# GpSimd start-up: an elementwise power over the layer-norm scratch tiles, ahead of the `zeros_up` signal

A Trainium2 kernel in raw Bass, reviewed for correctness before it was run.

## The reference

~~~python
import numpy as np
import jax
import jax.numpy as jnp
def _softmax(x, axis=-1):
    return jax.nn.softmax(x, axis=axis)
def _gelu(x):
    return jax.nn.gelu(x, approximate=True)
def _silu(x):
    return jax.nn.silu(x)
def _sigmoid(x):
    return jax.nn.sigmoid(x)
def _layernorm(x, axis=-1, eps=1e-05):
    m = jnp.mean(x, axis=axis, keepdims=True)
    v = jnp.var(x, axis=axis, keepdims=True)
    return (x - m) / jnp.sqrt(v + eps)
def _scatter_add(tgt, idx, src, axis=0):
    return tgt.at[idx].add(src)
def _segment_sum(src, seg, n):
    return jax.ops.segment_sum(src, seg, n)
kernel_name = 'mk_macaron_d2_jaxref_r8_ff5736'
def setup_inputs(seed: int=0):
    np.random.seed(seed)
    _w = jnp.asarray
    def _L0_attn_setup():
        import jax, jax.numpy as jnp
        import numpy as np
        from math import sqrt
        N_HEAD = 16
        W_SCALE = 0.02
        def _reference_tuple_inner(x, W_dq, W_uq, W_dkv, W_uk, W_uv, W_o):
            B, T, C = x.shape
            nh = N_HEAD
            hs = C // nh
            n_kvl = W_dkv.shape[0]
            k_eff = (W_dq.T @ W_uq.T @ W_uk).reshape(nh, hs, n_kvl)
            v_eff = jnp.transpose((W_uv.T @ W_o.T).reshape(n_kvl, nh, hs), (1, 0, 2))
            c_kv = x @ W_dkv.T
            q = x @ W_dq.T @ W_uq.T
            q = q.reshape(B, T, nh, hs)
            q_lat = jnp.einsum('bqhd,hdl->bhql', q, k_eff)
            attn = jnp.einsum('bhql,bkl->bhqk', q_lat, c_kv) / sqrt(hs)
            causal = jnp.tril(jnp.ones((T, T), dtype=bool))
            attn = jnp.where(causal[None, None], attn, -jnp.inf)
            attn = jax.nn.softmax(attn, axis=-1)
            y_lat = jnp.einsum('bhqk,bkl->bhql', attn, c_kv)
            y = jnp.einsum('bhql,hld->bqhd', y_lat, v_eff).reshape(B, T, C)
            return (y, c_kv)
        key = jax.random.key(seed)
        ks = jax.random.split(key, 7)
        B, T, C = (2, 256, 128)
        QL, KVL = (64, 64)
        return {'x': jax.random.normal(ks[0], (B, T, C), dtype=jnp.float32), 'W_dq': jax.random.normal(ks[1], (QL, C), dtype=jnp.float32) * W_SCALE, 'W_uq': jax.random.normal(ks[2], (C, QL), dtype=jnp.float32) * W_SCALE, 'W_dkv': jax.random.normal(ks[3], (KVL, C), dtype=jnp.float32) * W_SCALE, 'W_uk': jax.random.normal(ks[4], (C, KVL), dtype=jnp.float32) * W_SCALE, 'W_uv': jax.random.normal(ks[5], (C, KVL), dtype=jnp.float32) * W_SCALE, 'W_o': jax.random.normal(ks[6], (C, C), dtype=jnp.float32) * W_SCALE}
    _L0_attn_in = _L0_attn_setup()
    def _L0_ffn_setup():
        import jax, jax.numpy as jnp
        import numpy as np
        B, L, M = (4, 256, 128)
        G, E = (8, 8)
        CAP_FACTOR = 2.0
        def _ffn_size(m, widening=8.0):
            f = int(widening * m) * 2 // 3
            return f + (8 - f) % 8
        H = _ffn_size(M)
        def _gating_top2(logits, C):
            Gd, Sd, Ed = logits.shape
            raw = jax.nn.softmax(logits, axis=-1)
            idx1 = jnp.argmax(raw, axis=-1)
            m1 = jax.nn.one_hot(idx1, Ed, dtype=logits.dtype)
            gate1 = jnp.sum(raw * m1, axis=-1)
            rest = raw * (1.0 - m1)
            idx2 = jnp.argmax(rest, axis=-1)
            m2 = jax.nn.one_hot(idx2, Ed, dtype=logits.dtype)
            gate2 = jnp.sum(rest * m2, axis=-1)
            p1 = jnp.cumsum(m1, axis=-2) - m1
            m1 = m1 * (p1 < C).astype(m1.dtype)
            p1 = jnp.sum(p1 * m1, axis=-1)
            m1_flat = jnp.sum(m1, axis=-1)
            m1_count = jnp.sum(m1, axis=-2)
            p2 = jnp.cumsum(m2, axis=-2) - m2 + m1_count[:, None, :]
            m2 = m2 * (p2 < C).astype(m2.dtype)
            p2 = jnp.sum(p2 * m2, axis=-1)
            m2_flat = jnp.sum(m2, axis=-1)
            gate1 = gate1 * m1_flat
            gate2 = gate2 * m2_flat
            c1 = (gate1[..., None] * jax.nn.one_hot(idx1, Ed, dtype=jnp.float32))[..., None] * jax.nn.one_hot(p1.astype(jnp.int32), C, dtype=jnp.float32)[:, :, None, :]
            c2 = (gate2[..., None] * jax.nn.one_hot(idx2, Ed, dtype=jnp.float32))[..., None] * jax.nn.one_hot(p2.astype(jnp.int32), C, dtype=jnp.float32)[:, :, None, :]
            combine = (c1 + c2).astype(logits.dtype)
            dispatch = (combine != 0).astype(logits.dtype)
            return (dispatch, combine)
        key = jax.random.key(seed)
        k0, k1, k2, k3, k4 = jax.random.split(key, 5)
        return {'inputs': jax.random.normal(k0, (B, L, M), jnp.float32), 'router_w': jax.random.normal(k1, (M, E), jnp.float32) * 0.02, 'w0_kernel': jax.random.normal(k2, (E, M, H), jnp.float32) * 0.02, 'w1_kernel': jax.random.normal(k3, (E, M, H), jnp.float32) * 0.02, 'wo_kernel': jax.random.normal(k4, (E, H, M), jnp.float32) * 0.02}
    _L0_ffn_in = _L0_ffn_setup()
    def _L1_attn_setup():
        import jax, jax.numpy as jnp
        import numpy as np
        N_HEADS = 16
        key = jax.random.key(seed)
        k_x, k_q, k_k, k_v, k_o = jax.random.split(key, 5)
        N, S, D = (8, 512, 128)
        scale = 0.02
        return {'x': jax.random.normal(k_x, (N, S, D), dtype=jnp.float32), 'Wq': jax.random.normal(k_q, (D, D), dtype=jnp.float32) * scale, 'Wk': jax.random.normal(k_k, (D, D), dtype=jnp.float32) * scale, 'Wv': jax.random.normal(k_v, (D, D), dtype=jnp.float32) * scale, 'Wo': jax.random.normal(k_o, (D, D), dtype=jnp.float32) * scale, 'bo': jnp.zeros((D,), dtype=jnp.float32)}
    _L1_attn_in = _L1_attn_setup()
    def _L1_ffn_setup():
        import jax, jax.numpy as jnp
        import numpy as np
        B, T, C = (2, 64, 128)
        I = 512
        E = 8
        K = 2
        key = jax.random.key(seed)
        ks = jax.random.split(key, 8)
        s = 0.02
        return {'x': jax.random.normal(ks[0], (B, T, C), jnp.float32), 'Wr1': jax.random.normal(ks[1], (C, C // 4), jnp.float32) * s, 'br1': jnp.zeros((C // 4,), jnp.float32), 'Wr2': jax.random.normal(ks[2], (C // 4, E), jnp.float32) * s, 'br2': jnp.zeros((E,), jnp.float32), 'Ws1': jax.random.normal(ks[3], (C, I), jnp.float32) * s, 'bs1': jnp.zeros((I,), jnp.float32), 'Ws2': jax.random.normal(ks[4], (I, C), jnp.float32) * s, 'bs2': jnp.zeros((C,), jnp.float32), 'We1': jax.random.normal(ks[5], (E, C, I), jnp.float32) * s, 'be1': jnp.zeros((E, I), jnp.float32), 'We2': jax.random.normal(ks[6], (E, I, C), jnp.float32) * s, 'be2': jnp.zeros((E, C), jnp.float32)}
    _L1_ffn_in = _L1_ffn_setup()
    _d = {'L0_attn_x': _L0_attn_in['x'], 'L0_attn_W_dq': _L0_attn_in['W_dq'], 'L0_attn_W_uq': _L0_attn_in['W_uq'], 'L0_attn_W_dkv': _L0_attn_in['W_dkv'], 'L0_attn_W_uk': _L0_attn_in['W_uk'], 'L0_attn_W_uv': _L0_attn_in['W_uv'], 'L0_attn_W_o': _L0_attn_in['W_o'], 'L0_ffn_router_w': _L0_ffn_in['router_w'], 'L0_ffn_w0_kernel': _L0_ffn_in['w0_kernel'], 'L0_ffn_w1_kernel': _L0_ffn_in['w1_kernel'], 'L0_ffn_wo_kernel': _L0_ffn_in['wo_kernel'], 'L1_attn_Wq': _L1_attn_in['Wq'], 'L1_attn_Wk': _L1_attn_in['Wk'], 'L1_attn_Wv': _L1_attn_in['Wv'], 'L1_attn_Wo': _L1_attn_in['Wo'], 'L1_attn_bo': _L1_attn_in['bo'], 'L1_ffn_Wr1': _L1_ffn_in['Wr1'], 'L1_ffn_br1': _L1_ffn_in['br1'], 'L1_ffn_Wr2': _L1_ffn_in['Wr2'], 'L1_ffn_br2': _L1_ffn_in['br2'], 'L1_ffn_Ws1': _L1_ffn_in['Ws1'], 'L1_ffn_bs1': _L1_ffn_in['bs1'], 'L1_ffn_Ws2': _L1_ffn_in['Ws2'], 'L1_ffn_bs2': _L1_ffn_in['bs2'], 'L1_ffn_We1': _L1_ffn_in['We1'], 'L1_ffn_be1': _L1_ffn_in['be1'], 'L1_ffn_We2': _L1_ffn_in['We2'], 'L1_ffn_be2': _L1_ffn_in['be2']}
    _x0 = _d['L0_attn_x']
    _d['L0_attn_x'] = jax.random.normal(jax.random.fold_in(jax.random.key(seed), 1), (4, 512, 128), dtype=_x0.dtype)
    del _x0
    return _d
def reference(L0_attn_x, L0_attn_W_dq, L0_attn_W_uq, L0_attn_W_dkv, L0_attn_W_uk, L0_attn_W_uv, L0_attn_W_o, L0_ffn_router_w, L0_ffn_w0_kernel, L0_ffn_w1_kernel, L0_ffn_wo_kernel, L1_attn_Wq, L1_attn_Wk, L1_attn_Wv, L1_attn_Wo, L1_attn_bo, L1_ffn_Wr1, L1_ffn_br1, L1_ffn_Wr2, L1_ffn_br2, L1_ffn_Ws1, L1_ffn_bs1, L1_ffn_Ws2, L1_ffn_bs2, L1_ffn_We1, L1_ffn_be1, L1_ffn_We2, L1_ffn_be2):
    def _L0_attn_ref(x, W_dq, W_uq, W_dkv, W_uk, W_uv, W_o):
        import jax, jax.numpy as jnp
        import numpy as np
        from math import sqrt
        N_HEAD = 16
        W_SCALE = 0.02
        def _reference_tuple_inner(x, W_dq, W_uq, W_dkv, W_uk, W_uv, W_o):
            B, T, C = x.shape
            nh = N_HEAD
            hs = C // nh
            n_kvl = W_dkv.shape[0]
            k_eff = (W_dq.T @ W_uq.T @ W_uk).reshape(nh, hs, n_kvl)
            v_eff = jnp.transpose((W_uv.T @ W_o.T).reshape(n_kvl, nh, hs), (1, 0, 2))
            c_kv = x @ W_dkv.T
            q = x @ W_dq.T @ W_uq.T
            q = q.reshape(B, T, nh, hs)
            q_lat = jnp.einsum('bqhd,hdl->bhql', q, k_eff)
            attn = jnp.einsum('bhql,bkl->bhqk', q_lat, c_kv) / sqrt(hs)
            causal = jnp.tril(jnp.ones((T, T), dtype=bool))
            attn = jnp.where(causal[None, None], attn, -jnp.inf)
            attn = jax.nn.softmax(attn, axis=-1)
            y_lat = jnp.einsum('bhqk,bkl->bhql', attn, c_kv)
            y = jnp.einsum('bhql,hld->bqhd', y_lat, v_eff).reshape(B, T, C)
            return (y, c_kv)
        return _reference_tuple_inner(x, W_dq, W_uq, W_dkv, W_uk, W_uv, W_o)[0]
    def _L0_ffn_ref(inputs, router_w, w0_kernel, w1_kernel, wo_kernel):
        import jax, jax.numpy as jnp
        import numpy as np
        B, L, M = (4, 256, 128)
        G, E = (8, 8)
        CAP_FACTOR = 2.0
        def _ffn_size(m, widening=8.0):
            f = int(widening * m) * 2 // 3
            return f + (8 - f) % 8
        H = _ffn_size(M)
        def _gating_top2(logits, C):
            Gd, Sd, Ed = logits.shape
            raw = jax.nn.softmax(logits, axis=-1)
            idx1 = jnp.argmax(raw, axis=-1)
            m1 = jax.nn.one_hot(idx1, Ed, dtype=logits.dtype)
            gate1 = jnp.sum(raw * m1, axis=-1)
            rest = raw * (1.0 - m1)
            idx2 = jnp.argmax(rest, axis=-1)
            m2 = jax.nn.one_hot(idx2, Ed, dtype=logits.dtype)
            gate2 = jnp.sum(rest * m2, axis=-1)
            p1 = jnp.cumsum(m1, axis=-2) - m1
            m1 = m1 * (p1 < C).astype(m1.dtype)
            p1 = jnp.sum(p1 * m1, axis=-1)
            m1_flat = jnp.sum(m1, axis=-1)
            m1_count = jnp.sum(m1, axis=-2)
            p2 = jnp.cumsum(m2, axis=-2) - m2 + m1_count[:, None, :]
            m2 = m2 * (p2 < C).astype(m2.dtype)
            p2 = jnp.sum(p2 * m2, axis=-1)
            m2_flat = jnp.sum(m2, axis=-1)
            gate1 = gate1 * m1_flat
            gate2 = gate2 * m2_flat
            c1 = (gate1[..., None] * jax.nn.one_hot(idx1, Ed, dtype=jnp.float32))[..., None] * jax.nn.one_hot(p1.astype(jnp.int32), C, dtype=jnp.float32)[:, :, None, :]
            c2 = (gate2[..., None] * jax.nn.one_hot(idx2, Ed, dtype=jnp.float32))[..., None] * jax.nn.one_hot(p2.astype(jnp.int32), C, dtype=jnp.float32)[:, :, None, :]
            combine = (c1 + c2).astype(logits.dtype)
            dispatch = (combine != 0).astype(logits.dtype)
            return (dispatch, combine)
        Bb, Ll, Mm = inputs.shape
        S = Bb * Ll // G
        x = inputs.reshape(G, S, Mm)
        logits = jnp.einsum('GSM,ME->GSE', x, router_w)
        cap = int(CAP_FACTOR * S / E)
        C = (cap + 3) // 4 * 4
        dispatch, combine = _gating_top2(logits, C)
        expert_inputs = jnp.einsum('GSEC,GSM->EGCM', dispatch, x)
        layer_w0 = jnp.einsum('EGCM,EMH->EGCH', expert_inputs, w0_kernel)
        layer_w1 = jnp.einsum('EGCM,EMH->EGCH', expert_inputs, w1_kernel)
        hidden = jax.nn.gelu(layer_w0, approximate=True) * layer_w1
        expert_outputs = jnp.einsum('EGCH,EHM->EGCM', hidden, wo_kernel)
        out = jnp.einsum('EGCM,GSEC->GSM', expert_outputs, combine)
        return out.reshape(Bb, Ll, Mm)
    def _L1_attn_ref(x, Wq, Wk, Wv, Wo, bo):
        import jax, jax.numpy as jnp
        import numpy as np
        N_HEADS = 16
        N, S, D = x.shape
        H = N_HEADS
        hd = D // H
        q = (x @ Wq.T).reshape(N, S, H, hd).transpose(0, 2, 1, 3)
        k = (x @ Wk.T).reshape(N, S, H, hd).transpose(0, 2, 1, 3)
        v = (x @ Wv.T).reshape(N, S, H, hd).transpose(0, 2, 1, 3)
        att = jnp.einsum('nqhd,nkhd->nhqk', q, k)
        att = jax.nn.softmax(att / jnp.sqrt(jnp.asarray(hd, x.dtype)), axis=3)
        out = jnp.einsum('nhqk,nkhd->nqhd', att, v).reshape(N, S, D)
        return out @ Wo.T + bo
    def _L1_ffn_ref(x, Wr1, br1, Wr2, br2, Ws1, bs1, Ws2, bs2, We1, be1, We2, be2):
        import jax, jax.numpy as jnp
        import numpy as np
        B, T, C = (2, 64, 128)
        I = 512
        E = 8
        K = 2
        Bb, Tt, Cc = x.shape
        xf = x.reshape(-1, Cc)
        logits = jax.nn.relu(xf @ Wr1 + br1) @ Wr2 + br2
        gates = jax.nn.softmax(logits, axis=-1)
        tg, ti = jax.lax.top_k(gates, K)
        tg = jax.nn.softmax(tg / K, axis=-1)
        out = jax.nn.silu(xf @ Ws1 + bs1) @ Ws2 + bs2
        for e in range(E):
            h = jax.nn.silu(xf @ We1[e] + be1[e]) @ We2[e] + be2[e]
            w = jnp.sum(tg * (ti == e), axis=-1)
            out = out + w[:, None] * h
        return out.reshape(Bb, Tt, Cc)
    x = L0_attn_x
    x = x + 0.5 * _L0_ffn_ref(_layernorm(x, axis=-1), L0_ffn_router_w, L0_ffn_w0_kernel, L0_ffn_w1_kernel, L0_ffn_wo_kernel)
    x = x + _L0_attn_ref(_layernorm(x, axis=-1), L0_attn_W_dq, L0_attn_W_uq, L0_attn_W_dkv, L0_attn_W_uk, L0_attn_W_uv, L0_attn_W_o)
    x = x + 0.5 * _L0_ffn_ref(_layernorm(x, axis=-1), L0_ffn_router_w, L0_ffn_w0_kernel, L0_ffn_w1_kernel, L0_ffn_wo_kernel)
    x = x + 0.5 * _L1_ffn_ref(_layernorm(x, axis=-1), L1_ffn_Wr1, L1_ffn_br1, L1_ffn_Wr2, L1_ffn_br2, L1_ffn_Ws1, L1_ffn_bs1, L1_ffn_Ws2, L1_ffn_bs2, L1_ffn_We1, L1_ffn_be1, L1_ffn_We2, L1_ffn_be2)
    x = x + _L1_attn_ref(_layernorm(x, axis=-1), L1_attn_Wq, L1_attn_Wk, L1_attn_Wv, L1_attn_Wo, L1_attn_bo)
    x = x + 0.5 * _L1_ffn_ref(_layernorm(x, axis=-1), L1_ffn_Wr1, L1_ffn_br1, L1_ffn_Wr2, L1_ffn_br2, L1_ffn_Ws1, L1_ffn_bs1, L1_ffn_Ws2, L1_ffn_bs2, L1_ffn_We1, L1_ffn_be1, L1_ffn_We2, L1_ffn_be2)
    return x
_drawn_inputs = setup_inputs
def setup_inputs(seed=0):
    import zlib
    import numpy as np
    out = dict(_drawn_inputs(seed))
    spreads = {'L1_attn_bo': (0.0, 0.497),
     'L1_ffn_br1': (0.0, 2.0),
     'L1_ffn_br2': (0.0, 0.284),
     'L1_ffn_bs1': (0.0, 2.0),
     'L1_ffn_bs2': (0.0, 0.518),
     'L1_ffn_be1': (0.0, 2.0),
     'L1_ffn_be2': (0.0, 0.617)}
    factors = {'L0_attn_W_dq': 8.0,
     'L0_attn_W_uq': 8.0,
     'L0_attn_W_dkv': 8.0,
     'L0_attn_W_uk': 8.0,
     'L0_attn_W_uv': 8.0,
     'L0_attn_W_o': 8.0,
     'L0_ffn_router_w': 8.0,
     'L0_ffn_w0_kernel': 8.0,
     'L0_ffn_w1_kernel': 8.0,
     'L0_ffn_wo_kernel': 8.0,
     'L1_attn_Wq': 8.0,
     'L1_attn_Wk': 8.0,
     'L1_attn_Wv': 4.587,
     'L1_attn_Wo': 4.513,
     'L1_ffn_Wr1': 8.0,
     'L1_ffn_Wr2': 4.004,
     'L1_ffn_Ws1': 5.98,
     'L1_ffn_Ws2': 3.199,
     'L1_ffn_We1': 8.0,
     'L1_ffn_We2': 3.265}
    for name, (base, spread) in spreads.items():
        noise = np.random.default_rng([zlib.crc32(name.encode()), seed]).standard_normal(out[name].shape)
        drawn = base * np.exp(spread * noise) if base else spread * noise
        out[name] = jnp.asarray(drawn.astype(out[name].dtype))
    for name, factor in factors.items():
        out[name] = (out[name] * factor).astype(out[name].dtype)
    return out
~~~

## The kernel before

This version passed the check below.

Parts that the change does not touch are left out, as marked.

~~~python
from contextlib import ExitStack
import concourse.bass as bass
from concourse import mybir
F32 = mybir.dt.float32
F32R = mybir.dt.float32r
F16 = mybir.dt.float16
U32 = mybir.dt.uint32
I32 = mybir.dt.int32
BF16 = mybir.dt.bfloat16
ALU = mybir.AluOpType
ACT = mybir.ActivationFunctionType
AX = mybir.AxisListType.X
P = 128
BATCH, SEQ, C = 4, 512, 128
TOK = BATCH * SEQ
TILES = TOK // P
QT = SEQ // P
BLOCKS = TOK // 512
EPS = 1e-5
G, E = 8, 8
GTOK = TOK // G
CAP = (int(2.0 * GTOK / E) + 3) // 4 * 4
HID0 = 688
HCH = -(-HID0 // P)
HP = 8 * -(-HID0 // (8 * HCH))
HSZ = [min(HP, HID0 - HP * c) for c in range(HCH)]
SLOTS = E * CAP
SPLITS0 = HCH // 2
SPLIT_AT = {HCH - SPLITS0 + k: slice(2 * HP * k, min(2 * HP * (k + 1), HID0)) for k in range(SPLITS0)}
OUT0 = [2, 3, 4, 7]
DOWN0 = [4, 7]
TURN = [2, 4]
RING0 = 4
EP = SLOTS // P
HID1 = 512
ICH = HID1 // P
E1 = E + 1
RH = C // 4
RING = 8
POOL_HEADS = 4
TOP = 2
STATIC = E
SLOTS1 = 256
SPARE = TOP * TOK // SLOTS1 - 1
ROWS1 = SLOTS1 // P
X_RING = 4
TABLE = (STATIC + SPARE) * SLOTS1 // P
UNITS1 = BLOCKS + STATIC + SPARE
TILE_ORDER = [0, 1] + [v for n in range(6) for v in (STATIC + 2 * n, STATIC + 2 * n + 1, 2 + n)] + list(range(STATIC + 12, STATIC + SPARE))
FIRST_SPARE = BLOCKS + TILE_ORDER.index(STATIC)
# ... lines 51 to 58 left out
POOL_UNITS = BLOCKS
OH_CHUNK = 8
SPARE_RING = 4
GROUPS1 = 8
NH = 16
HD = C // NH
KVL = 64
QUADS = NH // 4
UNITS = BATCH * QUADS
SCALE = float(HD) ** -0.5
NEG = -1e30
MROW = 3 * HD
MAXIMA = [(r, blocks) for r in range(4) for blocks in ((QT - 2, 0), (QT - 1,), (1,))]
NMAX = len(MAXIMA)
MAX_FIRST = [0, 2, 3, 5, 6, 8, 9, 10]
MAX_SECOND = {0: 1, 2: 4, 4: 7, 7: 11}
WEIGH = [(kt, q, q + (SEQ - P * kt) // 2) for kt in range(QT) for q in (P * kt, P * kt + (SEQ - P * kt) // 2)][:5]
WEIGH_LAST = [(QT - 2, SEQ - P, SEQ), (QT - 1, SEQ - P, SEQ)]
VW = 32
F1_LOADS = 6
EARLY = 4 * SLOTS // HID1
SPLIT_ORDER = [("up", e) for e in range(EARLY)] + [("router", 0), ("up", E)] + [("up", e) for e in range(EARLY, E)] + \
              [("down", E)] + [("down", e) for e in range(E)]
FIRST_DOWN = SPLIT_ORDER.index(("down", E))
SPLITS = len(SPLIT_ORDER)
CONST_PARTS = [("ident", P), ("upper", P), ("zeros", SEQ - P), ("mask_qk", P), ("mask_kq", P), ("rev", E),
# ... lines 85 to 87 left out
CONST_AT = {}
CONST_N = 0
# ... lines 90 to 135 left out
def program(nc, a, const, out):
    ctx = ExitStack()
    with ctx:
        where = {}
        def sb(name, shape, dt=F32):
            where[name] = -(-nc.sbuf_base // 32) * 32
            return ctx.enter_context(nc.sbuf_tensor(name, shape, dt))
        def over(name, under, skip, shape, dt):
            return nc.alloc_sbuf_tensor_at(name, shape, dt, offset=where[under] + skip)
        def sem(name):
            return ctx.enter_context(nc.semaphore(name))
        def sems(phase, names):
            return {n: sem(f"{phase}_{n}") for n in names.split()}
        K = sb("consts", [P, CONST_N])
# ... lines 150 to 152 left out
        IDENT, IOTA = const_part("ident"), const_part("iota")
        REV = const_part("rev")
        CAUSAL = K[:, CONST_AT["zeros"][0]:CONST_AT["mask_qk"][1]]
        Q_LO, K_LO, K_ONE = const_part("q_lo"), const_part("k_lo"), const_part("k_one")
# ... lines 157 to 161 left out
        X = sb("X", [P, TILES, C])
        normed = sb("normed", [P, 2 * TOK])
        XN = normed[:, 0:TOK].rearrange("p (t c) -> p t c", t=TILES)
        XT = normed[:, TOK:2 * TOK]
        XTH = over("xt_high", "normed", 4 * TOK, [P, TOK], F32R)
        unused = sb("unused", [1, 1])
        stats = sb("stats", [P, TILES, 6])
        mv = sb("mv", [P, TILES, 2])
        std = sb("std", [P, TILES])
        rstd = sb("rstd", [P, TILES])
        def te(name, dt=F32):
            return sb(name, [P, TILES, E], dt)
# ... lines 174 to 190 left out
        XNH = over("xn_high", "cmb", 0, [P, TILES, C], F32R)
        XNL = over("xn_low", "normed", 0, [P, TILES, C], F32R)
        XTL = over("xt_low", "cmb", 0, [P, TOK], F32R)
# ... lines 194 to 250 left out
        xn_d = nc.dram_tensor("xn_d", (TOK, C), F32).ap()
        y_d = nc.dram_tensor("y_d", ((STATIC + SPARE) * SLOTS1, C), F32).ap()
# ... lines 253 to 286 left out
        heads_d = nc.dram_tensor("heads_d", (BATCH, NH, SEQ, HD), F32).ap()
        orec = sb("orec", [P, 16])
        otmp = sb("otmp", [P, 16, HD])
        prepared = [(uqT, KVL, C), (woT0, C, C), (wq_rep[:, :, 0:3, :], C, C), (mqT, C, C), (keffT, KVL, C), (veff, KVL, C),
                    (wk_rep[:, :, 0:3, :], C, C), (wv[:, :], C, C)] + \
                   [(wqkv[:, C * n:C * n + C], C, C) for n in range(3)] + \
                   [(woT1[:, :], C, C), (be1c[:, :, :].rearrange("p e c -> p (e c)"), P, E1 * ICH), (be2c[:, :], P, E1)]
        repeated = (2, 6)
        pairs = [ctx.enter_context(nc.psum_tensor(f"banks{n}", [P, 2, 512], F32)) for n in range(4)]
        B = [pairs[n // 2][:, n % 2, :] for n in range(8)]
        DISP_H, DISP_L = (B[5], B[6]), (B[7], B[2])
        pvs = [B[n][:, 0:NH * HD].rearrange("p (q d) -> p q d", q=NH) for n in range(2)]
        def experts_of(bank, at, n):
            return bank[:, at:at + n * E].rearrange("p (t e) -> p t e", e=E)
        logits1 = experts_of(B[4], 0, TILES)
        ranks = experts_of(B[4], TILES * E, TILES + 1)
        table = B[4][:, (2 * TILES + 1) * E:(2 * TILES + 1) * E + TABLE]
        slot = experts_of(B[4], (2 * TILES + 1) * E + TABLE, TILES)
        gates_p, key_p = [experts_of(B[5], n * TILES * E, TILES) for n in range(2)]
        m12_p = experts_of(B[5], 2 * TILES * E, PAIRS1)
        m1_p, m2_p = [experts_of(B[5], n * TILES * E, TILES) for n in (2, 3)]
        b_p, a_p = [B[5][:, n * PAIRS1:(n + 1) * PAIRS1] for n in range(2)]
        token_p = B[5][:, 2 * PAIRS1:2 * PAIRS1 + TILES]
        at = 2 * PAIRS1 + TILES
        b_up, a_up = [B[5][:, at + n * PAIRS1:at + (n + 1) * PAIRS1].bitcast(U32) for n in range(2)]
        pos_p = B[5][:, at + 2 * PAIRS1:at + 3 * PAIRS1]
        pre_p = B[4][:, (3 * TILES + 1) * E + TABLE:(3 * TILES + 1) * E + TABLE + E * E].rearrange("p (e f) -> p e f", f=E)
        from_p = B[4][:, (3 * TILES + 1) * E + TABLE + E * E:(3 * TILES + 1) * E + TABLE + E * E + E]
        x_in, ident_in, const_in, aw_in, f0_in, f1_in, consts_up, zeros_up, x_out = [
            sem(n) for n in "x_in ident_in const_in aw_in f0_in f1_in consts_up zeros_up x_out".split()]
        vec_self, pool_self = sem("vec_self"), sem("pool_self")
        prep_ps, prep_sb = sem("prep_ps"), sem("prep_sb")
        ln = sems("ln", "var std xn xt_ps xt xl")
        split_h, split_l, d1_in = sem("split_h"), sem("split_l"), sem("d1_in")
        mx0 = sems("mx0", "xh xlo w_in0 w_in1 wo_in0 wo_in1 wh wl oh ol m1 p1 m1c p2 gates gt cmb ei el hh rest")
        F0 = ("logits shifted ex disp disp_ps up gelu hid down eo eot_ps eot ct_ps ct out x")
        F1 = ("xn_out ones_row h1_ps h1 logits shifted ex m ranked oh table idx spare dlt tanh up silu hi rest_s rest down "
              "sh xg0 xg1 xg2 xg3 xt xh xl ys turned taken y_out0 y_out1 sw0 sw1 sw2 sw3 yg0 yg1 yg2 yg3 got x")
        AT = ("v_ps v va a_full a_hi a_free mx_ps mx nm_hi nm nm_dma st exp pv os heads")
        MX = "qkv_ps qkv prod made sc_ps sub ex pv_free pv o o_out rows ot_ps ot out_ps x"
        PH = [sems("f0a", F0), sems("at0", AT), sems("f0b", F0),
              sems("f1", F1), sems("at1", MX)]
        PH.append(dict(PH[3]))
        for half, s in enumerate(PH):
            s["half"] = half
            s["split"] = {3: 0, 5: 1}.get(half)
            s["pass"] = {0: 0, 2: 1}.get(half)
            s["pass1"] = {3: 0, 5: 1}.get(half)
        PER1 = dict(xn_out=64, ones_row=1, h1_ps=4, h1=4, logits=1, shifted=1, ex=1, m=1, ranked=1, oh=PAIRS1 // OH_CHUNK, table=1, idx=1,
                    spare=1, dlt=1, tanh=1, up=ICH * UNITS1, silu=ICH * UNITS1, hi=UNITS1 - POOL_UNITS, rest_s=ICH * POOL_UNITS,
                    rest=ICH * (UNITS1 - POOL_UNITS), down=UNITS1, sh=BLOCKS, xt=STATIC + SPARE, xh=STATIC + SPARE, xl=STATIC + SPARE,
                    ys=STATIC + SPARE, turned=UNITS1, taken=UNITS1,
                    y_out0=16 * -(-(STATIC + SPARE) // 2), y_out1=16 * ((STATIC + SPARE) // 2),
                    yg0=128, yg1=128, yg2=128, yg3=128, got=GROUPS1, x=BLOCKS)
        for r in range(X_RING):
            PER1[f"xg{r}"] = 16 * ROWS1 * len(range(r, STATIC + SPARE, X_RING))
        for r in range(SPARE_RING):
            PER1[f"sw{r}"] = 64 * len(range(r, SPARE, SPARE_RING))
        def n1(s, name, n):
            return n + s["pass1"] * PER1[name]
        def projected(n):
            return 2 + n if isinstance(n, int) and n < 6 else 6
        block = ctx.enter_context(nc.Block())
        x_turned = B[4][:, 0:SLOTS1]
        def head_products(queries, slot, q0, q1):
            n = q1 - q0
            q4 = queries.rearrange("p (q d) -> p q d", q=n).unsqueeze(3).to_broadcast([P, n, HD, NH])
            k4 = kvT_t[:, slot, 0, :, :].unsqueeze(1).to_broadcast([P, n, HD, NH])
            return prod[:, slot % 2, :].rearrange("p (q d k) -> p q d k", q=NH, d=HD)[:, q0:q1, :, :], q4, k4
        def expert_weights(n):
            which, e = SPLIT_ORDER[n]
            if which == "router":
                return wr1[:, :], wr1_h[:, :], wr1_l[:, :]
            if which == "up":
                return u1[:, e, :], u1h[:, e, :], u1l[:, e, :]
            return [w[:, e, :, :].rearrange("p c o -> p (c o)") for w in (d1, d1h, d1l)]
        def nm_dmas(eng, s, units):
            for u, j in units:
                eng.wait_ge(s["nm"], u + 1)
                for part in range(2):
                    eng.dma_start(qs[j][MROW + part:MROW + part + 97:32, :].bitcast(F32), nm[:, part, :].bitcast(F32))\
                       .then_inc(s["nm_dma"], 16)
        @block.sync
        def _(sp):
            sp.dma_start(IDENT, const[:, 0:P]).then_inc(ident_in, 16)
            xv = a["L0_attn_x"].rearrange("b (t p) c -> p (b t) c", p=P)
            for q in range(4):
                sp.dma_start(X[:, 4 * q:4 * q + 4, :], xv[:, 4 * q:4 * q + 4, :]).then_inc(x_in, 16)
            sp.dma_start(K[:, P:], const[:, P:]).then_inc(const_in, 16)
            sp.dma_start(rw[:, :], a["L0_ffn_router_w"]).then_inc(f0_in, 16)
            for n, name in (("dq", "L0_attn_W_dq"), ("uq", "L0_attn_W_uq"), ("dkv", "L0_attn_W_dkv"),
                            ("uk", "L0_attn_W_uk"), ("uv", "L0_attn_W_uv"), ("o", "L0_attn_W_o"),
                            ("q1", "L1_attn_Wq"), ("k1", "L1_attn_Wk"), ("v1", "L1_attn_Wv"), ("o1", "L1_attn_Wo")):
                sp.dma_start(awk[n], a[name]).then_inc(aw_in, 16)
            sp.dma_start(bo_r[:, :], a["L1_attn_bo"].rearrange("(o c) -> o c", o=1)).then_inc(aw_in, 16)
            f1 = "L1_ffn_"
            sp.dma_start(be1_rows[0:E * ICH, :], a[f1 + "be1"].rearrange("e (c p) -> (e c) p", p=P)).then_inc(aw_in, 16)
            sp.dma_start(be1_rows[E * ICH:E1 * ICH, :], a[f1 + "bs1"].rearrange("(c p) -> c p", p=P)).then_inc(aw_in, 16)
            sp.dma_start(be2_rows[0:E, :], a[f1 + "be2"]).then_inc(aw_in, 16)
            sp.dma_start(be2_rows[E:E + 1, :], a[f1 + "bs2"].rearrange("(o c) -> o c", o=1)).then_inc(aw_in, 16)
            sp.dma_start(wr1[:, :], a[f1 + "Wr1"]).then_inc(f1_in, 16)
            sp.dma_start(br1c[:, :], a[f1 + "br1"].rearrange("(p o) -> p o", o=1)).then_inc(f1_in, 16)
            sp.dma_start(wr2[0:RH, :], a[f1 + "Wr2"]).then_inc(f1_in, 16)
            sp.dma_start(wr2[RH:RH + 1, :], a[f1 + "br2"].rearrange("(o e) -> o e", o=1)).then_inc(f1_in, 16)
            def load_up(n, e):
                for k, w in enumerate(("w0", "w1")):
                    sp.dma_start(w_f[n][:, k, :], a[f"L0_ffn_{w}_kernel"][bass.ds(e, 1), :, :].rearrange("e m h -> m (e h)"))\
                      .then_inc(mx0[f"w_in{n}"], 16)
            def load_out(n, e):
                wo = a["L0_ffn_wo_kernel"][bass.ds(e, 1), :, :].rearrange("e h m -> (e h) m")
                sp.dma_start(wo_s[n][0:HP, 0:HCH - 1, :], wo[0:HP * (HCH - 1), :].rearrange("(c p) m -> p c m", p=HP))\
                  .then_inc(mx0[f"wo_in{n}"], 16)
                sp.dma_start(wo_s[n][0:HSZ[-1], HCH - 1, :], wo[HP * (HCH - 1):HID0, :]).then_inc(mx0[f"wo_in{n}"], 16)
            def experts(s):
                for n in range(2):
                    load_up(n, n)
                    load_out(n, n)
                with sp.Fori(0, E // 2 - 1) as i:
                    for n in range(2):
                        sp.wait_ge(s["up"], HCH * (2 * i + n + 1))
                        load_up(n, 2 * i + n + 2)
                        sp.wait_ge(s["down"], 2 * i + n + 1)
                        load_out(n, 2 * i + n + 2)
            def maxima(s):
                nm_dmas(sp, s, [(0, 0), (1, 1)])
                with sp.Fori(0, 3) as i:
                    nm_dmas(sp, s, [(4 * i + 2 + n, (2 + n) % 4) for n in range(4)])
                nm_dmas(sp, s, [(14, 2), (15, 3)])
            def mixing(s):
                with sp.Fori(0, BATCH) as i:
                    for n in range(4):
                        sp.wait_ge(s["o"], 4 * i + n + 1)
                        sp.dma_start(heads_d[bass.ds(i, 1), :, P * n:P * n + P, :].rearrange("b h p d -> p (b h) d"),
                                     o_all[:, bass.ds(4 * i + n, 1), :].rearrange("p t (h d) -> p (t h) d", h=NH))\
                          .then_inc(s["o_out"], 16)
                    sp.wait_ge(s["o_out"], 64 * i + 64)
                    rows = heads_d[bass.ds(i, 1), :, :, :].rearrange("b h s d -> (b h s d)")
                    sp.dma_start(o_rows[:, bass.ds(4 * i, 4), :], rows.rearrange("(t p c) -> p t c", p=P, c=C))\
                      .then_inc(s["rows"], 16)
            def mixture1(s):
                for q in range(BLOCKS):
                    sp.wait_ge(ln["xn"], TILES * s["half"] + 4 * q + 4)
                    sp.dma_start(xn_d.rearrange("(t p) c -> p t c", p=P)[:, 4 * q:4 * q + 4, :], XN[:, 4 * q:4 * q + 4, :])\
                      .then_inc(s["xn_out"], 16)
                def spare_weights(i):
                    r = i % SPARE_RING
                    e = sp.value_load(spare_e[0:1, i:i + 1], min_val=0, max_val=E - 1)
                    for dst, src in ((spare_uh, u1h), (spare_ul, u1l)):
                        sp.dma_start(dst[r][:, :].bitcast(F32), src[:, bass.ds(e, 1), :].rearrange("p e h -> p (e h)").bitcast(F32))\
                          .then_inc(s[f"sw{r}"], 16)
                    for dst, src in ((spare_dh, d1h), (spare_dl, d1l)):
                        sp.dma_start(dst[r][:, :, :].rearrange("p c o -> p (c o)").bitcast(F32),
                                     src[:, bass.ds(e, 1), :, :].rearrange("p e c o -> p (e c o)").bitcast(F32))\
                          .then_inc(s[f"sw{r}"], 16)
                def y_rows(v):
                    sp.wait_ge(s["taken"], n1(s, "taken", BLOCKS + v + 1))
                    rows = slice(SLOTS1 * TILE_ORDER[v], SLOTS1 * (TILE_ORDER[v] + 1))
                    sp.dma_start(y_d[rows, :].rearrange("(s p) c -> p s c", p=P), y_t[:, v % 2, :, :])\
                      .then_inc(s[f"y_out{v % 2}"], 16)
                sp.wait_ge(s["spare"], n1(s, "spare", 1))
                sp.wait_ge(s["xn_out"], n1(s, "xn_out", 16 * BLOCKS))
                sp.wait_ge(ln["xt_ps"], BLOCKS * (s["half"] + 1))
                spare_weights(0)
                sp.wait_ge(s["up"], n1(s, "up", ICH * BLOCKS))
                spare_weights(1)
                sp.wait_ge(s["logits"], s["pass1"] + 1)
                spare_weights(3)
                sp.wait_ge(s["turned"], n1(s, "turned", BLOCKS))
                spare_weights(2)
                for v in range(STATIC + SPARE):
                    done = spare_of(BLOCKS + v)
                    if done is not None and done + SPARE_RING < SPARE:
                        sp.wait_ge(s["down"], n1(s, "down", BLOCKS + v + 1))
                        spare_weights(done + SPARE_RING)
                    y_rows(v)
            experts(PH[0])
            sp.dma_start(u1[:, 0:E, :], a[f1 + "We1"].rearrange("e c i -> c e i")).then_inc(f1_in, 16)
            sp.dma_start(u1[:, E, :], a[f1 + "Ws1"]).then_inc(f1_in, 16)
            maxima(PH[1])
            sp.wait_ge(PH[0]["down"], E)
            experts(PH[2])
            sp.wait_ge(PH[2]["up"], HCH * E)
            for e in range(E):
                sp.dma_start(d1[:, e, :, :], a[f1 + "We2"][e].rearrange("(c p) o -> p c o", p=P)).then_inc(d1_in, 16)
            sp.dma_start(d1[:, E, :, :], a[f1 + "Ws2"].rearrange("(c p) o -> p c o", p=P)).then_inc(d1_in, 16)
            mixture1(PH[3])
            mixing(PH[4])
            mixture1(PH[5])
            for q in range(4):
                sp.wait_ge(PH[5]["x"], n1(PH[5], "x", q + 1))
                sp.dma_start(out.rearrange("b (t p) c -> p (b t) c", p=P)[:, 4 * q:4 * q + 4, :],
                             X[:, 4 * q:4 * q + 4, :]).then_inc(x_out, 16)
            sp.wait_ge(x_out, 64)
        @block.gpsimd
        def _(pool):
            ch = Chain(pool, pool_self)
            pool.memset(ones_b[:, :], 1.0)
            pool.memset(ones[:, :], 1.0)
            pool.memset(wq_rep[:, :, :, :], 0.0)
            pool.memset(wk_rep[:, :, :, :], 0.0)
            pool.memset(m_b[:, TILES, :], 0.0).then_inc(zeros_up, 1)
            def token_low(s):
                for q in range(BLOCKS):
                    pool.wait_ge(mx0["xh"], BLOCKS * s["pass"] + q + 1)
                    pool.wait_ge(ln["xt_ps"], BLOCKS * s["half"] + q + 1)
                    part = slice(4 * q, 4 * q + 4)
                    pool.tensor_tensor(XNL[:, part, :], XN[:, part, :], XNH[:, part, :].bitcast(F32), ALU.subtract)\
                        .then_inc(mx0["xlo"], 1)
            def first_low(s):
                pool.wait_ge(mx0["gates"], s["pass"] + 1)
                pool.wait_ge(mx0["wh"], SPLITS0 * (E * s["pass"] + 1))
                pool.tensor_tensor(w_l[0][:, :, :], w_f[0], w_h[:, :, :].bitcast(F32), ALU.subtract).then_inc(mx0["wl"], SPLITS0)
            def low_parts(s):
                def pair(i, last=False):
                    for n in range(2):
                        e = E * s["pass"] + 2 * i + n
                        for k, (rows, c) in enumerate(((HP, slice(0, HCH - 1)), (HSZ[-1], slice(HCH - 1, HCH)))):
                            pool.wait_ge(mx0["oh"], 2 * e + k + 1)
                            pool.tensor_tensor(wo_l[n][0:rows, c, :], wo_s[n][0:rows, c, :], wo_h[0:rows, n, c, :].bitcast(F32),
                                               ALU.subtract).then_inc(mx0["ol"], 1)
                        if n == 0 and s["pass"] == 1:
                            pool.tensor_tensor(u1l[:, bass.ds(i, 1), :], u1[:, bass.ds(i, 1), :],
                                               u1h[:, bass.ds(i, 1), :].bitcast(F32), ALU.subtract).then_inc(split_l, 1)
                        if not (last and n == 1):
                            gate(4 * i + 2 * n + 2, 1 - n)
                            for k, hc in enumerate(SPLIT_AT.values()):
                                pool.wait_ge(mx0["wh"], SPLITS0 * (e + 1) + k + 1)
                                pool.tensor_tensor(w_l[1 - n][:, :, hc], w_f[1 - n][:, :, hc], w_h[:, :, hc].bitcast(F32),
                                                   ALU.subtract).then_inc(mx0["wl"], 1)
                def gate(t, half):
                    rows = wide_r[:, bass.ds(t, 2), :].bitcast(F32).rearrange("p t (e c) -> p t e c", e=E)
                    dst = cmb[:, 2 * half:2 * half + 2, :].rearrange("p t (e c) -> p t e c", e=E)
                    pool.tensor_tensor(dst, rows, rest[:, bass.ds(t, 2), :].unsqueeze(3).to_broadcast([P, 2, E, CAP]), ALU.mult)\
                        .then_inc(mx0["cmb"], 1)
                pool.wait_ge(mx0["gt"], s["pass"] + 1)
                pool.wait_ge(s["disp_ps"], G)
                if s["pass"] == 1:
                    pool.wait_ge(split_h, EARLY)
                gate(0, 0)
                with pool.Fori(0, E // 2 - 1) as i:
                    pair(i)
                pair(E // 2 - 1, last=True)
            def values(s):
                def fill(b, j):
                    pool.tensor_copy(va[j][:, :, :, 0:HD],
                                     vtok[:, bass.ds(4 * b, 4), 4 * HD * j:4 * HD * (j + 1)]
                                     .rearrange("p t (r d) -> p t r d", r=4)).then_inc(s["va"], 1)
                pool.wait_ge(s["v"], 4)
                for j in range(4):
                    ins = pool.memset(va[j][:, :, :, :], 0.0)
                ch.step(ins)
                for j in range(4):
                    pool.memset(va[j][:, :, :, HD:HD + 1], 1.0)
                for j in range(4):
                    fill(0, j)
                with pool.Fori(0, 3) as i:
                    for j in range(4):
                        pool.wait_ge(s["pv"], 4 * i + j + 1)
                        fill(i + 1, j)
            def mixing(s):
                def products(u, j):
                    pool.wait_ge(s["qkv"], u + 1)
                    if not (isinstance(u, int) and u < 2):
                        pool.wait_ge(s["sc_ps"], u - 1)
                    pool.tensor_tensor(*head_products(q_t[:, j, :], j, NH - POOL_HEADS, NH), ALU.mult).then_inc(s["prod"], 1)
                def weigh(u, j):
                    pool.wait_ge(s["ex"], u + 1)
                    if not (isinstance(u, int) and u < 2):
                        pool.wait_ge(s["pv_free"], u - 1)
                    p4 = pr_t[:, j, :, :].unsqueeze(2).to_broadcast([P, NH, HD, NH])
                    v4 = kvT_t[:, j, 1, :, :].unsqueeze(1).to_broadcast([P, NH, HD, NH])
                    pool.tensor_tensor(pvp[:, j % 2, :].rearrange("p (q d k) -> p q d k", q=NH, d=HD), p4, v4, ALU.mult)\
                        .then_inc(s["pv"], 1)
                def step(u, j, first=False, last=False):
                    if not last:
                        products(u + 1, (j + 1) % 4)
                    if not first:
                        weigh(u - 1, (j + 3) % 4)
                products(0, 0)
                step(0, 0, first=True)
                for u in range(1, 4):
                    step(u, u)
                with pool.Fori(1, BATCH - 1) as i:
                    for n in range(4):
                        step(4 * i + n, n)
                for n in range(4):
                    step(12 + n, n, last=(n == 3))
                weigh(15, 3)
                pool.wait_ge(s["o"], TILES)
                bias_row(PH[5])
            def bias_row(s):
                pool.memset(h1[RH:RH + 1, :], 1.0).then_inc(s["ones_row"], 1)
            def split_weights():
                for n in range(EARLY, SPLITS):
                    full, hi, lo = expert_weights(n)
                    pool.wait_ge(split_h, n + 1)
                    if n == EARLY + 6:
                        pool.wait_ge(PH[2]["eot_ps"], G)
                        pool.wait_ge(split_l, n)
                        bias_row(PH[3])
                        pool.wait_ge(PH[3]["ones_row"], 1)
                    if n >= EARLY + 4:
                        pool.wait_ge(ln["xn"], TILES * PH[3]["half"] + (4 if n < EARLY + 6 else TILES))
                    pool.tensor_tensor(lo, full, hi.bitcast(F32), ALU.subtract).then_inc(split_l, 1)
                pool.wait_ge(split_l, SPLITS)
            def mixture1(s):
                for k in range(POOL_UNITS * ICH):
                    pool.wait_ge(s["silu"], n1(s, "silu", k + 1))
                    pool.tensor_tensor(hid_l[:, k % RING, :], hid_f[:, k % RING, :],
                                       hid_h[:, k % RING, :].bitcast(F32), ALU.subtract).then_inc(s["rest_s"], 1)
                pool.wait_ge(s["idx"], n1(s, "idx", 1))
                pool.wait_ge(s["xn_out"], n1(s, "xn_out", 16 * BLOCKS))
                for v in range(STATIC + SPARE):
                    if v >= X_RING:
                        pool.wait_ge(s["xt"], n1(s, "xt", v - X_RING + 1))
                    for k in range(ROWS1):
                        at = ROWS1 * TILE_ORDER[v] + k
                        pool.indirect_dma_start(x_t[:, v % X_RING, k, :], None, xn_d[:, :],
                                                bass.IndirectOffsetOnAxis(ap=idx_u[:, at:at + 1], axis=0))\
                            .then_inc(s[f"xg{v % X_RING}"], 16)
                pool.wait_ge(s["y_out0"], n1(s, "y_out0", 16 * -(-(STATIC + SPARE) // 2)))
                pool.wait_ge(s["y_out1"], n1(s, "y_out1", 16 * ((STATIC + SPARE) // 2)))
                for g in range(GROUPS1):
                    if g >= 4:
                        pool.wait_ge(s["got"], n1(s, "got", g - 3))
                    for n in range(4):
                        col = TILES * (n % 2) + 2 * g + n // 2
                        pool.indirect_dma_start(yk[:, g % 4, n, :], None, y_d[:, :],
                                                bass.IndirectOffsetOnAxis(ap=pos_u[:, col:col + 1], axis=0))\
                            .then_inc(s[f"yg{g % 4}"], 16)
            token_low(PH[0])
            first_low(PH[0])
            low_parts(PH[0])
            values(PH[1])
            token_low(PH[2])
            first_low(PH[2])
            low_parts(PH[2])
            split_weights()
            mixture1(PH[3])
            mixing(PH[4])
            mixture1(PH[5])
        @block.scalar
        def _(act):
            roots = 0
            def norm_std(t0, t1):
                nonlocal roots
                roots += 1
                act.wait_ge(ln["var"], roots)
                act.activation(std[:, t0:t1], std[:, t0:t1], ACT.Sqrt).then_inc(ln["std"], 1)
            def norm_block(s, q):
                act.wait_ge(ln["xt_ps"], BLOCKS * s["half"] + q + 1)
                dst = XT if s["split"] is None else XTH
                act.activation(dst[:, 512 * q:512 * q + 512], B[q % 2], ACT.Copy).then_inc(ln["xt"], 1)
            def norm(s):
                for q in range(BLOCKS):
                    norm_block(s, q)
            def rectify(s, q):
                act.wait_ge(s["h1_ps"], n1(s, "h1_ps", q + 1))
                act.activation(h1[0:RH, 512 * q:512 * q + 512], B[2 + q % 2][0:RH, :], ACT.Relu,
                               bias=br1c[:, 0:1]).then_inc(s["h1"], 1)
            def high_weights(first, last):
                for n in range(first, last):
                    full, hi, _ = expert_weights(n)
                    if n == FIRST_DOWN:
                        act.wait_ge(d1_in, 16 * E1)
                    act.activation(hi, full, ACT.Copy).then_inc(split_h, 1)
            def take(k):
                dst, rows, cols = prepared[k]
                act.wait_ge(prep_ps, k + 1)
                src = B[k % 2][0:rows, 0:cols]
                if k in repeated:
                    src = src.rearrange("p (h d) -> p h d", h=NH).unsqueeze(2).to_broadcast([P, NH, 3, HD])
                act.activation(dst, src, ACT.Copy).then_inc(prep_sb, 1)
            def mixture0(s, first):
                norm(s)
                for q in range(BLOCKS):
                    act.wait_ge(ln["xn"], TILES * s["half"] + 4 * q + 4)
                    act.activation(XNH[:, 4 * q:4 * q + 4, :], XN[:, 4 * q:4 * q + 4, :], ACT.Copy).then_inc(mx0["xh"], 1)
                act.wait_ge(s["shifted"], 1)
                act.activation(ex[:, :, :], lg[:, :, :], ACT.Exp).then_inc(s["ex"], 1)
                act.activation(unused[:, :], IDENT[0:1, 0:1], ACT.Gelu_apprx_tanh)
                if not first:
                    act.wait_ge(f1_in, 16 * F1_LOADS)
                    high_weights(0, EARLY)
                if first:
                    act.wait_ge(zeros_up, 1)
                act.wait_ge(mx0["w_in0"], 32 + 16 * E * s["pass"])
                act.activation(w_h[:, :, :], w_f[0], ACT.Copy).then_inc(mx0["wh"], SPLITS0)
                for g in range(G):
                    act.wait_ge(s["disp_ps"], g + 1)
                    act.activation(ei_h[:, :, g, :], DISP_H[g % 2].rearrange("p (e c) -> p e c", e=E), ACT.Copy)
                    act.activation(ei_l[:, :, g, :], DISP_L[g % 2].rearrange("p (e c) -> p e c", e=E), ACT.Copy)\
                       .then_inc(mx0["el"], 1)
                    if first:
                        for k in range(2 * g, min(2 * g + 2, len(prepared))):
                            take(k)
                act.sem_inc(s["eo"], 2)
                def outputs(i, n):
                    act.wait_ge(s["down"], 2 * i + n + 1)
                    act.activation(eo[:, :, bass.ds(2 * i + n, 1), :].rearrange("p g e c -> p g (e c)"),
                                   B[DOWN0[n]].rearrange("p (g c) -> p g c", g=G), ACT.Copy).then_inc(s["eo"], 1)
# ... lines 688 to 881 left out
        def _(dve):
# ... lines 883 to 894 left out
            def norm_stats(t0, t1):
# ... lines 896 to 902 left out
                parts += 1
                dve.tensor_scalar(std[:, t0:t1], mv[:, t0:t1, 1], EPS, None, ALU.add).then_inc(ln["var"], 1)
            def norm_apply(t0, t1, part):
                dve.wait_ge(ln["std"], part)
                ch.step(dve.reciprocal(rstd[:, t0:t1], std[:, t0:t1]))
                for t in range(t0, t1):
                    dve.tensor_scalar(XN[:, t, :], X[:, t, :], mv[:, t, 0:1], rstd[:, t:t + 1], ALU.subtract, ALU.mult)\
                       .then_inc(ln["xn"], 1)
            def low_block(s, q):
# ... lines 912 to 1000 left out
            COLS, TOKEN, E_SLOTS, SPARE_SLOTS, E_ID, SPARE_ID = [
                const_part(n) for n in "cols token e_slots spare_slots e_id spare_id".split()]
            BELOW = const_part("below").rearrange("p (e f) -> p e f", f=E)
# ... lines 1004 to 1773 left out
INPUTS = ["L0_attn_x", "L0_attn_W_dq", "L0_attn_W_uq", "L0_attn_W_dkv", "L0_attn_W_uk", "L0_attn_W_uv", "L0_attn_W_o",
# ... lines 1775 to 1778 left out
def kernel(**inputs):
# ... lines 1780 to 1784 left out
    for name in INPUTS:
        v = np.ascontiguousarray(inputs[name])
        arrays["in_" + name] = v
        args[name] = nc.dram_tensor("in_" + name, v.shape, F32, kind="ExternalInput").ap()
    arrays["in_const"] = constants()
    const = nc.dram_tensor("in_const", (P, CONST_N), F32, kind="ExternalInput").ap()
    out = nc.dram_tensor("out_x", (BATCH, SEQ, C), F32, kind="ExternalOutput").ap()
# ... lines 1792 to 1795 left out
~~~

## The change

The GpSimd preamble gains three steps that exercise an elementwise power on that engine. `rstd` is filled with 2.0 and `std` with -0.5, then `std` becomes `rstd ** std`, a reciprocal square root computed without the ScalarE table. Each step goes through the engine's `Chain`, so it completes before the next one starts. The two tiles are the layer-norm scratch, which each normalisation fills again, so the results of the kernel stay as they were.

~~~diff
--- before.py
+++ after.py
@@ -483,8 +483,11 @@
             pool.memset(ones_b[:, :], 1.0)
             pool.memset(ones[:, :], 1.0)
             pool.memset(wq_rep[:, :, :, :], 0.0)
             pool.memset(wk_rep[:, :, :, :], 0.0)
+            ch.step(pool.memset(rstd[:, :], 2.0))
+            ch.step(pool.memset(std[:, :], -0.5))
+            ch.step(pool.tensor_tensor(std[:, :], rstd[:, :], std[:, :], ALU.pow))
             pool.memset(m_b[:, TILES, :], 0.0).then_inc(zeros_up, 1)
             def token_low(s):
                 for q in range(BLOCKS):
                     pool.wait_ge(mx0["xh"], BLOCKS * s["pass"] + q + 1)
~~~

## The check

The check is the build for the chip, then a run in the instruction-level simulator with its race detector on. The run must end, and the outputs must be finite and agree with the reference within bounds. The ways it can end:

A. it passes
B. a data race: two accesses to the same memory (SBUF, PSUM or DRAM) that nothing orders, a PSUM bank conflict among them
C. a semaphore race: a wait that different increments can meet, or an increment or clear that is not ordered with a wait and can change what the wait sees
D. deadlock or hang: instructions wait on each other for ever, whether the build finds the cycle, the simulator stops, or the run times out
E. NaN or inf turns up in an output or on the way
F. wrong values: finite, but they differ from the reference by more than the check allows
G. a read of memory that was never written or still holds another tile's data, or an access out of bounds
H. the build refuses the kernel: no space, an operand or instruction that the hardware rules do not allow, or a check of the builder such as low-precision accumulation
I. the chip stops the program with an error

## The review, before the run

The change adds no buffer and no named semaphore. It makes GpSimd a third engine that touches `std` and a second one that touches `rstd`, both `[P, TILES]` with TILES = 16. The question is who else touches them early and what orders the two.

**`std` across engines.** VectorE writes it in `norm_stats`: `dve.tensor_scalar(std[:, t0:t1], mv[:, t0:t1, 1], EPS, None, ALU.add).then_inc(ln["var"], 1)`. ScalarE waits on `ln["var"]`, applies `Sqrt` in place and increments `ln["std"]`. VectorE waits on that in `norm_apply`. These three are ordered among themselves, but none of these waits names a GpSimd semaphore.

The first normalisation depends on X, which SP loads and signals on `x_in`. Before the new instructions GpSimd does not wait for the normalisation, and it does not release it. The new `pool.memset(std[:, :], -0.5)` and the power write to `std` are therefore unordered with the VectorE write, the ScalarE read and write, and the reciprocal's read.

**`rstd` across engines.** `dve.reciprocal(rstd[:, t0:t1], std[:, t0:t1])` writes it, and the 16 `XN` instructions read it as a per-partition scalar. `pool.memset(rstd[:, :], 2.0)` and the power's read of `rstd` are unordered with both.

**What could order them.** `pool_self` is the `Chain` semaphore, and in the code shown it is given only to GpSimd's own chain. It orders the three new instructions with each other and no other engine with them.

`zeros_up` is raised after the power has completed, so a waiter on it would be safe. The wait in view is ScalarE's `if first: act.wait_ge(zeros_up, 1)`. It comes after `norm(s)`, the `XNH` copies and `act.wait_ge(s["shifted"], 1)`. By then the first normalisation has already used `std` and `rstd`, so the wait is too late.

A VectorE wait on `zeros_up` at the head of its block would close this. Lines 883 to 894 and 896 to 902 are not shown. The first normalisation needs only X, so there was no earlier reason for such a wait.

**Timing does not help.** GpSimd first fills four tiles, including the two zeroed weight replicas, while SP loads X. The GpSimd writes may well land first. Nothing makes them do so, and a detector that follows semaphores reports the pair either way. If they landed late, `std` would read 2^-0.5 = 0.707 or `rstd` would read 2.0, giving finite wrong values.

**GpSimd to GpSimd.** Each instruction works on the same partitions, and `ch.step` waits on each before the next. The power overwrites its second input at identical addresses, element for element. This is safe.

**Counts.** Three more `ch.step` calls come before the one in `values`. `Chain` is hidden, but its call sites pass no count, so it must keep its own. `zeros_up` still gets one increment, after the earlier memsets. No wait is lost and no cycle appears, because the new waits concern only GpSimd's own finished work.

**Build.** `ALU.pow` in a GpSimd `tensor_tensor` is the only such use in view. The operands are fp32, in SBUF, of equal shape and starting at partition 0, so layout and alignment are fine. Whether the builder takes this operator on this engine cannot be closed from the code. It is the main alternative outcome.

**Reads and numerics.** Both power inputs are fully written first. 2.0 to the -0.5 is finite. No PSUM is touched and no access leaves its tile.

The place that deserves least trust is the pair of memsets and the power on `std` and `rstd`, set against VectorE's first `norm_stats` and `norm_apply`.

A 0.08, B 0.66, C 0.01, D 0.01, E 0.01, F 0.02, G 0.01, H 0.19, I 0.01

Forecast: B

## The result

The version failed with a data race.

~~~text
RaceCondition: Single-core race (core 0)
WRITE(std) without proper synchronization with prior op WRITE(std) which is Pool instruction #12, but this WRITE is only synchronized with Pool instructions through #4.
Prior Instruction I-1277 :  PL TensorTensor wait:S[pool_self]>=2 out=[dt.float32@std_set:[[16, 128], [1, 16]]] in=[dt.float32@rstd_set:[[16, 128], [1, 16]], dt.float32@std_set:[[16, 128], [1, 16]]] op=AluOpType.pow  update:S[pool_self]++1
Current Instruction I-4369 : DVE TensorScalarPtr wait:S[vec_self]>=2 out=[dt.float32@std_set:[[16, 128], [1, 16]]] in=[dt.float32@mv_set+1:[[32, 128], [2, 16]], 0.00001] op0=AluOpType.add reverse0=False op1=AluOpType.bypass reverse1=False apply_transpose=False is_tensor_scalar_addr=False is_scalar_tensor_tensor=False is_tensor_tensor_scan=False negate_second_output=False  update:S[ln_var]++1
~~~

## Why

The three added lines put GpSimd writes on `std` and `rstd`, which belong to the layer norm shared by VectorE and ScalarE. Nothing orders the new writes with that work.

The first access in the message is the power, `pool.tensor_tensor(std[:, :], rstd[:, :], std[:, :], ALU.pow)`. It is printed as `PL TensorTensor` with `wait:S[pool_self]>=2`, so it had waited for the two memsets before it. Its output covers all 128 partitions and 16 columns of `std`.

The second access is a VectorE add of 0.00001 to every second column of `mv`, starting at column 1. It writes the same 16 columns of `std` and ends in `S[ln_var]++1`. That is the line in `norm_stats`: `dve.tensor_scalar(std[:, t0:t1], mv[:, t0:t1, 1], EPS, None, ALU.add).then_inc(ln["var"], 1)`, with `t0:t1` spanning all 16 tiles. The two footprints are identical.

VectorE's only wait on this instruction is on `vec_self`. The detector says VectorE is ordered after Pool instructions through #4, and the power is #12. The power precedes the add in the simulated run, but no chain of increments and waits makes it do so.

`ch.step` does not help. In the lines shown, `pool_self` is given only to GpSimd's chain, which orders the three new instructions among themselves. `zeros_up` is raised after the power in program order. The wait on it in view is ScalarE's `act.wait_ge(zeros_up, 1)` in `mixture0`, after `norm(s)` and after `shifted`, which is too late to protect the first use of `std`.

The same gap covers `rstd`. `dve.reciprocal(rstd[:, t0:t1], std[:, t0:t1])` is, in the lines shown, no better ordered against the GpSimd memset of `rstd` and the power's read of it. The run stopped at `std`, so this second pair was not reported.

No repair is shown. Removing the three added lines gives back the version that passed the check.

If the power is to stay, a separate scratch pair of tiles that no other engine touches removes the shared memory (not run; free SBUF space is not shown). The other way is one line, `dve.wait_ge(zeros_up, 1)`, before VectorE's first `norm_stats` (not run). That should be enough for `std` and `rstd` together. In the lines shown, ScalarE reaches `std` only after `ln["var"]`, which VectorE raises after the wait, and VectorE writes `rstd` later in its own order. It rests on the power being done when the `m_b` memset raises `zeros_up`. `ch.step` should give that, but `Chain` is not printed. No cycle arises, because the GpSimd preamble waits only on its own chain. Either way should be a cure, since the overlap goes or becomes ordered.

The choice of `ALU.pow` and the constants 2.0 and -0.5 have nothing to do with the race. The build accepted the power on GpSimd, since the instruction ran in the simulator.

Not settled: which normalisation the VectorE write belongs to. A wait of only 2 on `vec_self` fits the first one. How Pool instructions are numbered, and what ordered VectorE after Pool #4, is not shown either.

## On a chip

It could do harm: the Trainium skill's page "Trainium Architecture — The Big Picture" says the engines run in parallel and meet only through semaphores, and calls unsynchronised access to the same memory a real hazard. If a GpSimd write landed late, the layer norm could take in 2^-0.5 ≈ 0.707, the interim -0.5, an `rstd` of 2.0, or a power computed from values that another engine had written meanwhile. In the simulated run the GpSimd power came first, and no chip run shows whether it ever lands late.

## The review in hindsight

The review was right about letter and cause. The deciding step was to list every engine that writes `std`, then ask of each semaphore whether it orders GpSimd with VectorE. It found `pool_self` private to GpSimd and the `zeros_up` wait "too late". The reported pair, the power against the `norm_stats` add, is among those it named.

One step is flawed. It wrote that a late landing would give "finite wrong values" and counted only 0.707 and 2.0. The line `pool.memset(std[:, :], -0.5)` leaves -0.5 in `std` until the power runs, and ScalarE's in-place `Sqrt` could read it. What that `Sqrt` returns is not shown, so finiteness was assumed.

It gave 0.19 to a build refusal of `ALU.pow`. The build took it, so that doubt came to nothing.

## What to carry to other kernels

When a change borrows an existing scratch tile, list every engine that already reads or writes that tile and find the semaphore wait that orders each of them with the new access. A chain on one engine's own semaphore, on which no other engine waits, does not order that engine with any other. A signal raised after the new write does not protect the uses of the tile that another engine makes before it waits on that signal, directly or through a third engine; check also that the write has completed when the signal is raised. That the tile is filled again later does not make an earlier write safe, because two unordered writes are already a race.
